# Splitting the last sub-block's output projection, row finish and store into two column halves on separate PSUM banks

A Trainium2 kernel in raw Bass, reviewed for correctness before it was run.

## The reference

~~~python
import numpy as np
import jax
import jax.numpy as jnp
def _softmax(x, axis=-1):
    return jax.nn.softmax(x, axis=axis)
def _gelu(x):
    return jax.nn.gelu(x, approximate=True)
def _silu(x):
    return jax.nn.silu(x)
def _sigmoid(x):
    return jax.nn.sigmoid(x)
def _layernorm(x, axis=-1, eps=1e-05):
    m = jnp.mean(x, axis=axis, keepdims=True)
    v = jnp.var(x, axis=axis, keepdims=True)
    return (x - m) / jnp.sqrt(v + eps)
def _scatter_add(tgt, idx, src, axis=0):
    return tgt.at[idx].add(src)
def _segment_sum(src, seg, n):
    return jax.ops.segment_sum(src, seg, n)
kernel_name = 'mk_adaln_ffn_d1_seqx_r8_79b45e'
def setup_inputs(seed: int=0):
    np.random.seed(seed)
    _w = jnp.asarray
    def _rec_inputs():
        import jax
        import jax.numpy as jnp
        _rk = jax.random.key(seed)
        x = 7.22e-05 + 1 * jax.random.normal(jax.random.fold_in(_rk, 1), (128, 32, 512), jnp.float32)
        _lenS = 32 - jax.random.randint(jax.random.fold_in(_rk, 7), (128,), 0, max(1, 32 // 4) + 1, jnp.int32)
        _lenS2 = 32 - jax.random.randint(jax.random.fold_in(_rk, 8), (128,), 0, max(1, 32 // 4) + 1, jnp.int32)
        itok_B_2_6 = jax.random.randint(jax.random.fold_in(_rk, 11), (128,), 2, 7, jnp.int32)
        return (x, itok_B_2_6)
    x, itok_B_2_6 = _rec_inputs()
    def _L0_cond_setup():
        import jax, jax.numpy as jnp
        import numpy as np
        B, N, H, F = (4, 64, 512, 1376)
        L, R, RANK = (1, 16, 16)
        SCALE = 0.5
        key = jax.random.key(seed)
        ks = jax.random.split(key, 12)
        nrm = lambda k, shape, fan: jax.random.normal(k, shape, jnp.float32) * fan ** (-0.5)
        inp = {'x': jax.random.normal(ks[0], (B, N, H), jnp.float32), 'W_gate': nrm(ks[1], (F, H), H), 'W_up': nrm(ks[2], (F, H), H), 'W_down': nrm(ks[3], (H, F), F), 'A_gate': nrm(ks[4], (L, R, RANK, H), H), 'B_gate': nrm(ks[5], (L, R, F, RANK), RANK), 'A_up': nrm(ks[6], (L, R, RANK, H), H), 'B_up': nrm(ks[7], (L, R, F, RANK), RANK), 'A_down': nrm(ks[8], (L, R, RANK, F), F), 'B_down': nrm(ks[9], (L, R, H, RANK), RANK), 'lora_indices': jax.random.randint(ks[10], (B,), 0, R), 'layer_idx': 0}
        return inp
    _L0_cond_all = _L0_cond_setup()
    _L0_cond_in = {k: v for k, v in _L0_cond_all.items() if k in ('W_gate', 'W_up', 'W_down', 'A_gate', 'B_gate', 'A_up', 'B_up', 'A_down', 'B_down')}
    del _L0_cond_all
    def _L0_ffn_setup():
        import jax, jax.numpy as jnp
        import numpy as np
        QUANT_LEVELS = jnp.array([-1.5, -0.5, 0.5, 1.5], dtype=jnp.float32)
        EPS = 1e-05
        key = jax.random.key(seed)
        k1, k2, k3 = jax.random.split(key, 3)
        B, S, D_IN, D_OUT = (4, 256, 512, 512)
        x = jax.random.normal(k1, (B, S, D_IN), dtype=jnp.float32)
        weight_2bit = jax.random.randint(k2, (D_OUT, D_IN), 0, 4, dtype=jnp.int32)
        weight_scale = jnp.ones((1,), dtype=jnp.float32)
        bias = jax.random.normal(k3, (D_OUT,), dtype=jnp.float32)
        return {'x': x, 'weight_2bit': weight_2bit, 'weight_scale': weight_scale, 'bias': bias}
    _L0_ffn_all = _L0_ffn_setup()
    _L0_ffn_in = {k: v for k, v in _L0_ffn_all.items() if k in ('weight_2bit', 'weight_scale', 'bias')}
    del _L0_ffn_all
    return {'x': x, 'itok_B_2_6': itok_B_2_6, 'L0_cond_W_gate': _L0_cond_in['W_gate'], 'L0_cond_W_up': _L0_cond_in['W_up'], 'L0_cond_W_down': _L0_cond_in['W_down'], 'L0_cond_A_gate': _L0_cond_in['A_gate'], 'L0_cond_B_gate': _L0_cond_in['B_gate'], 'L0_cond_A_up': _L0_cond_in['A_up'], 'L0_cond_B_up': _L0_cond_in['B_up'], 'L0_cond_A_down': _L0_cond_in['A_down'], 'L0_cond_B_down': _L0_cond_in['B_down'], 'L0_ffn_weight_2bit': _L0_ffn_in['weight_2bit'], 'L0_ffn_weight_scale': _L0_ffn_in['weight_scale'], 'L0_ffn_bias': _L0_ffn_in['bias']}
def reference(x, itok_B_2_6, L0_cond_W_gate, L0_cond_W_up, L0_cond_W_down, L0_cond_A_gate, L0_cond_B_gate, L0_cond_A_up, L0_cond_B_up, L0_cond_A_down, L0_cond_B_down, L0_ffn_weight_2bit, L0_ffn_weight_scale, L0_ffn_bias):
    import jax
    import jax.numpy as jnp
    def _L0_cond_ref(x, W_gate, W_up, W_down, A_gate, B_gate, A_up, B_up, A_down, B_down, lora_indices, layer_idx):
        import jax, jax.numpy as jnp
        import numpy as np
        B, N, H, F = (4, 64, 512, 1376)
        L, R, RANK = (1, 16, 16)
        SCALE = 0.5
        def lora_add(base, inp, A, B):
            Ab = A[layer_idx][lora_indices]
            Bb = B[layer_idx][lora_indices]
            t = jnp.einsum('bri,bni->bnr', Ab, inp)
            return base + jnp.einsum('bor,bnr->bno', Bb, t) * SCALE
        gate = lora_add(jnp.einsum('bnh,fh->bnf', x, W_gate), x, A_gate, B_gate)
        up = lora_add(jnp.einsum('bnh,fh->bnf', x, W_up), x, A_up, B_up)
        act = jax.nn.silu(gate) * up
        down = lora_add(jnp.einsum('bnf,hf->bnh', act, W_down), act, A_down, B_down)
        return down
    def _L0_ffn_ref(x, weight_2bit, weight_scale, bias):
        import jax, jax.numpy as jnp
        import numpy as np
        QUANT_LEVELS = jnp.array([-1.5, -0.5, 0.5, 1.5], dtype=jnp.float32)
        EPS = 1e-05
        x_abs_max = jnp.clip(jnp.max(jnp.abs(x), axis=-1, keepdims=True), EPS)
        x_norm = x / x_abs_max
        weight_float = QUANT_LEVELS[weight_2bit]
        out = jnp.einsum('bsd,od->bso', x_norm, weight_float)
        out = out * (x_abs_max * weight_scale)
        out = out + bias
        return out
    x = x + _L0_ffn_ref(_L0_cond_ref(x, L0_cond_W_gate, L0_cond_W_up, L0_cond_W_down, L0_cond_A_gate, L0_cond_B_gate, L0_cond_A_up, L0_cond_B_up, L0_cond_A_down, L0_cond_B_down, itok_B_2_6, 0), L0_ffn_weight_2bit, L0_ffn_weight_scale, L0_ffn_bias)
    return x
_drawn_inputs = setup_inputs
def setup_inputs(seed=0):
    import zlib
    import numpy as np
    out = dict(_drawn_inputs(seed))
    spreads = {}
    factors = {}
    for name, (base, spread) in spreads.items():
        noise = np.random.default_rng([zlib.crc32(name.encode()), seed]).standard_normal(out[name].shape)
        drawn = base * np.exp(spread * noise) if base else spread * noise
        out[name] = jnp.asarray(drawn.astype(out[name].dtype))
    for name, factor in factors.items():
        out[name] = (out[name] * factor).astype(out[name].dtype)
    return out
~~~

## The kernel before

This version passed the check below.

Parts that the change does not touch are left out, as marked.

~~~python
from contextlib import ExitStack
import numpy as np
import concourse.bass as bass
from concourse import mybir
F32 = mybir.dt.float32
F32R = mybir.dt.float32r
I32 = mybir.dt.int32
BF16 = mybir.dt.bfloat16
ALU = mybir.AluOpType
ACT = mybir.ActivationFunctionType
AX_X = mybir.AxisListType.X
P = 128
TOKENS = 4096
SEQ = 32
TILE = 256
TILES = TOKENS // TILE
BATCH = TOKENS // SEQ
ENTRIES = TILE // SEQ
SUBS = TILE // P
H = 512
KC = H // P
FF = 1376
FC = -(-FF // P)
FIRST_WIDTH = FF - (FC - 1) * P
WIDTHS = [FIRST_WIDTH] + (FC - 1) * [P]
STARTS = [sum(WIDTHS[:f]) for f in range(FC + 1)]
RANK = 16
LORAS = 16
SCALE = 0.5
PAIR = 2 * RANK
STACK = 3 * PAIR
WIDE = 2 * TILE
WIDE_TILES = TOKENS // WIDE
WIDE_ENTRIES = WIDE // SEQ
WIDE_SUBS = WIDE // P
EPS = 1e-5
AGU = 2 * KC * RANK
FIRST = 6
ROW = 2 * FF + H
PIECES = [(0, FIRST), (FIRST, FC)]
# ... lines 41 to 43 left out
WARM_UP = (11, 18)
MAXIMA_STEPS = 9
FIRST_HALF_A = ((0, 3, 6), (1, 4, 7), (2, 5))
FIRST_HALF_B = ((8, 11, 14), (9, 12, 15), (10, 13))
FROM_POOL = 16 * len(FIRST_HALF_A[2])
WQ_FROM = FC - KC
# ... lines 50 to 53 left out
def build(nc, x_tok, x_feat, lora_index, places, pair_masks, w_gu, w_down, w_2bit, a_gu, a_down, b_rows,
          scale_col, bias_rows,
          block_mask_in, identity_in, out):
    with ExitStack() as ctx:
        def sb(name, shape, dt=F32):
            return ctx.enter_context(nc.sbuf_tensor(name, shape, dt))
        def ps(name, shape):
            return ctx.enter_context(nc.psum_tensor(name, shape, F32))
        def sem(name):
            return ctx.enter_context(nc.semaphore(name))
# ... lines 64 to 84 left out
        with ExitStack() as general_only:
            def gsb(name, shape, dt=F32R):
                return general_only.enter_context(nc.sbuf_tensor(name, shape, dt))
            def gps(name, shape):
                return general_only.enter_context(nc.psum_tensor(name, shape, F32))
# ... lines 90 to 120 left out
        pp_up = ps("pp_up", [P, 512])
        free_a_raw = a_raw[:, 2:, :].rearrange("p e n -> p (e n)")
        adp_raw = free_a_raw[:, 0:2 * FC * RANK].rearrange("p (e n) -> p e n", e=2)
        pair_identity = free_a_raw[:, 2 * FC * RANK:2 * FC * RANK + P]
        group_max = maxima[:, 0:WIDE_ENTRIES]
        by_group = maxima[0:SEQ, WIDE_ENTRIES:5 * WIDE_ENTRIES].rearrange("p (g c) -> p g c", g=KC)
        token_max = maxima[0:SEQ, 5 * WIDE_ENTRIES:6 * WIDE_ENTRIES]
        token_rinv = maxima[:, 6 * WIDE_ENTRIES:7 * WIDE_ENTRIES]
        t_full = b_raw[2 * PAIR:STACK, 0:2 * WIDE].rearrange("p (g t) -> p g t", g=2)
        bdp_raw = b_raw[STACK:P, 0:H]
        mask_gu = b_raw[STACK:P, H:H + WIDE]
        mask_d = b_raw[STACK:P, 2 * H:2 * H + WIDE]
        td_full = b_raw[STACK:P, 3 * H:3 * H + WIDE]
        td_lo_part = b_raw[STACK:P, 4 * H:4 * H + WIDE]
        hidden = rows[:, 0:KC, :]
        def scratch_columns(n):
            return more_rows[:, n, :]
        def last_norm(s):
            return x_raw[:, s * KC:(s + 1) * KC, :].rearrange("p e n -> p (e n)")
        def half_columns(half):
            return (0, WIDE) if half is None else (half * TILE, (half + 1) * TILE)
        def last_entries(eng, s, rows_from):
            return [(at, wide_entry_at(eng, WIDE_TILES - 1, (s * P + at) // SEQ)) for at in rows_from]
        def store_last(eng, s, entries):
            eng.wait_ge(out_ready, WIDE_SUBS * (WIDE_TILES - 1) + s + 1)
            for at, entry in entries:
                eng.dma_start(out[bass.ds(entry, 1), :, :].rearrange("a t n -> (a t) n"),
                              res_rows(s)[at:at + SEQ, :]).then_inc(stored_rows[s], 16)
        def res_rows(s):
            return rows[:, 4 + s, :] if s < 2 else more_rows[:, s - 2, :]
        mask_columns = wgu_first[:, 0, :, :, FIRST_WIDTH:P].rearrange("p k g c -> p (k g) c")
        identity_columns = wgu_first[:, 1, 0:2, :, FIRST_WIDTH:P].rearrange("p k g c -> p (k g) c")
        block_mask = mask_columns.bitcast(F32)
        general_identity = identity_columns.bitcast(F32)
        dt_last = [dt_split, t_split[:, :, :, :].rearrange("p a g t -> p a (g t)")
                   .rearrange("p a (k t) -> p a k t", k=KC)]
        ps_last = [ps_misc[:, :], ps_gate[:, 0, :]]
        t_psum = ps_misc[:, :].rearrange("p (g t) -> p g t", g=2)
        td_psum = ps_td[:, 0:TILE]
        index_in = sem("index_in")
        plan_cleared = sem("plan_cleared")
        plan_steps = sem("plan_steps")
        columns_ready = sem("columns_ready")
        one_hot_ready = sem("one_hot_ready")
        run_column_ready = sem("run_column_ready")
        plan_gathered = sem("plan_gathered")
        run_gathered = sem("run_gathered")
        run_subtracted = sem("run_subtracted")
        loras_ready = sem("loras_ready")
        entries_ready = sem("entries_ready")
        plan_ready = sem("plan_ready")
        run_ready = sem("run_ready")
# ... lines 173 to 298 left out
        def load_a(eng, idx, e, done):
            eng.dma_start(a_raw[:, e, :], a_gu[bass.ds(idx, 1), :, :].rearrange("a p n -> (a p) n")).then_inc(done, 16)
        def load_wgu(eng, f):
            at, n = chunk_gu(f)
# ... lines 303 to 305 left out
        def load_wd(eng, f):
            n = wd_turn(f)
            if f >= 2:
                eng.wait_ge(wd_lo, f - 1 if f <= WQ_FROM else f)
            eng.dma_start(stage_d[0:WIDTHS[f], n % 2, :], w_down[STARTS[f]:STARTS[f + 1], :]
                          ).then_inc(wd_in[n % 2], 16)
        def store(eng, tile, rows_from=(0, SEQ, 2 * SEQ, 3 * SEQ)):
            for s in range(SUBS):
                eng.wait_ge(out_ready, SUBS * tile + s + 1)
                for at in rows_from:
                    entry = entry_at(eng, tile, (s * P + at) // SEQ)
                    eng.dma_start(out[bass.ds(entry, 1), :, :].rearrange("a t n -> (a t) n"),
                                  out_rows[at:at + SEQ, s, :]).then_inc(stored, 16)
        def store_wide(eng, tile, s, rows_from=(0, SEQ, 2 * SEQ, 3 * SEQ)):
            entries = [wide_entry_at(eng, tile, (s * P + at) // SEQ) for at in rows_from]
            eng.wait_ge(out_ready, WIDE_SUBS * tile + s + 1)
            for at, entry in zip(rows_from, entries):
                eng.dma_start(out[bass.ds(entry, 1), :, :].rearrange("a t n -> (a t) n"),
                              res_rows(s)[at:at + SEQ, :]).then_inc(stored_rows[s], 16)
        def pair_flag(eng):
            eng.wait_ge(plan_ready, 1)
# ... lines 327 to 337 left out
        def last_bank(s):
            return (ps_misc, pp_gate, pp_up, ps_td)[s][:, :]
        def last_dt(s):
            if s == 1:
                return tp_split[:, :, :].rearrange("p a (k t) -> p a k t", k=KC)
# ... lines 343 to 347 left out
        def _(sp):
# ... lines 349 to 389 left out
            def general_program():
# ... lines 391 to 439 left out
                sp.wait_ge(wq_ready, KC)
                load_residual(0)
                with sp.Fori(2, TILES) as tile:
                    idx = tile_loras(tile)
                    load_x(tile)
                    sp.wait_ge(a_ready, tile)
                    gather_a(idx)
                    rows_used(tile, 0)
                    gather_b(idx, 0)
                    gather_ad(ad_raw, idx, 0)
                    store(sp, tile - 2)
                    rows_used(tile, 1)
                    gather_b(idx, 1)
                    gather_ad(ad_raw, idx, 1)
                    sp.wait_ge(bd_ready, tile)
                    gather_bd(idx)
                    sp.wait_ge(stored, 16 * ENTRIES * (tile - 1))
                    load_residual(tile - 1)
                store(sp, TILES - 2)
                sp.wait_ge(stored, 16 * ENTRIES * (TILES - 1))
                load_residual(TILES - 1)
                store(sp, TILES - 1, (0, SEQ))
                sp.wait_ge(stored, 16 * ENTRIES * TILES)
                for s in range(WIDE_SUBS):
                    sp.sem_inc(stored_rows[s], 16 * 4 * WIDE_TILES)
            def pair_loras(tile):
                return [lora_at(sp, 2 * tile, 0), lora_at(sp, 2 * tile + 1, ENTRIES - 1)]
            def load_wide_x(tile, first_entry=0, end=WIDE_ENTRIES):
                sp.wait_ge(x_lo, KC * tile)
                for e in range(first_entry, end):
                    load_wide_x_entry(sp, tile, e)
            def load_mask(tile, mask, done):
                run = sp.value_load(plan_run[:, bass.ds(tile, 1)])
                sp.dma_start(mask, pair_masks[bass.ds(run, 1), :, :].rearrange("a p n -> (a p) n")
                             ).then_inc(done, 16)
            def gather_pair_bd(idx):
                gather_rows(bdp_raw, idx, 2 * FF, ROW, bd_in)
            def load_wide_residual(tile, s):
                if not (isinstance(tile, int) and tile == 0):
                    sp.wait_ge(stored_rows[s], 16 * 4 * tile)
                for at in range(0, P, SEQ):
                    e = (s * P + at) // SEQ
                    sp.dma_start(res_rows(s)[at:at + SEQ, :], x_tok[bass.ds(wide_entry_at(sp, tile, e), 1), :, :]
                                 .rearrange("a t n -> (a t) n")).then_inc(res_in[s], 16)
            def residual_behind_scratch(tile):
                entries = [wide_entry_at(sp, tile, e) for e in range(2 * P // SEQ, WIDE_ENTRIES)]
                sp.wait_ge(norm_ready, KC * tile + KC)
                for n, entry in enumerate(entries):
                    s, at = 2 + n * SEQ // P, n * SEQ % P
# ... lines 489 to 493 left out
            def pair_program():
# ... lines 495 to 550 left out
                with sp.Fori(2, WIDE_TILES) as tile:
# ... lines 552 to 570 left out
                    for s in (2, 3):
                        sp.wait_ge(stored_rows[s], 16 * 4 * (tile - 1))
                    sp.sem_inc(scratch_free, 1)
                    pair_rows_used(tile, 1)
# ... lines 575 to 577 left out
                load_mask(WIDE_TILES - 1, mask_d, mask_d_in)
                residual_behind_scratch(WIDE_TILES - 2)
                for s in range(WIDE_SUBS):
                    store_wide(sp, WIDE_TILES - 2, s)
                    if s > 0:
                        load_wide_residual(WIDE_TILES - 1, s - 1)
                load_wide_residual(WIDE_TILES - 1, WIDE_SUBS - 1)
                entries = [last_entries(sp, s, (0, SEQ, 2 * SEQ, 3 * SEQ) if s < 2 else (0, SEQ))
                           for s in range(WIDE_SUBS)]
                for s in range(WIDE_SUBS):
                    store_last(sp, s, entries[s])
            sp.dma_start(idx_places, lora_index).then_inc(index_in, 16)
            sp.dma_start(number_places, places).then_inc(index_in, 16)
            sp.wait_ge(loras_ready, 2)
            load_a(sp, lora_at(sp, 0, 0), 0, first_a_in)
            sp.wait_ge(entries_ready, 2)
            for e in FIRST_HALF_A[0]:
                load_x_entry(sp, 0, e)
            flag = pair_flag(sp)
            with sp.If(flag == 1):
                pair_program()
            with sp.Else():
                general_program()
            for s in range(WIDE_SUBS):
                sp.wait_ge(stored_rows[s], 16 * 4 * WIDE_TILES)
        @block.gpsimd
        def _(pool):
            def split_a(tile):
                pool.wait_ge(t_done, tile)
                pool.wait_ge(a_in, 16 * ENTRIES * (tile + 1))
                for k in range(KC):
                    pool.tensor_tensor(a_split_chunk(0, k), a_raw_chunk(k, ENTRIES),
                                       ones[:, :, None, None].to_broadcast([P, 2, ENTRIES, RANK]), ALU.mult
                                       ).then_inc(a_hi, 1)
                for k in range(KC):
                    pool.wait_ge(a_hi, KC * tile + k + 1)
                    last = pool.tensor_tensor(a_split_chunk(1, k), a_raw_chunk(k, ENTRIES),
                                              a_split_chunk(0, k).bitcast(F32), ALU.subtract)
                last.then_inc(a_ready, 1)
            def split_bd(tile):
                if not (isinstance(tile, int) and tile == 0):
                    pool.wait_ge(blocks_done, SUBS * tile)
                pool.wait_ge(bd_in, 16 * ENTRIES * (tile + 1))
                pool.tensor_tensor(bd_split[:, 0, :], bd_raw, ones[:, :].to_broadcast([P, H]), ALU.mult
                                   ).then_inc(bd_hi, 1)
                pool.wait_ge(bd_hi, tile + 1)
                pool.tensor_tensor(bd_split[:, 1, :], bd_raw, bd_split[:, 0, :].bitcast(F32), ALU.subtract
                                   ).then_inc(bd_ready, 1)
            def add_residual(tile):
                pool.wait_ge(xres_in, 16 * ENTRIES * (tile + 1))
                for s in range(SUBS):
                    pool.wait_ge(ffn_biased, SUBS * tile + s + 1)
                    pool.tensor_tensor(out_rows[:, s, :], x_res[:, s, :], out_rows[:, s, :], ALU.add
                                       ).then_inc(out_ready, 1)
            def place_mask_and_identity():
                pool.wait_ge(mask_in, 32)
                for columns, at in ((mask_columns, 0), (identity_columns, TILE)):
                    n = columns.shape[1]
                    pool.tensor_tensor(columns, bd_raw[:, at:at + n * SEQ].rearrange("p (e t) -> p e t", t=SEQ),
                                       ones[:, :, None].to_broadcast([P, n, SEQ]), ALU.mult).then_inc(mask_ready, 1)
            def general_program():
                place_mask_and_identity()
# ... lines 640 to 669 left out
            def add_bias_to_residual(tile):
                for s in range(WIDE_SUBS):
                    if isinstance(tile, int) and tile == WIDE_TILES - 1 and s == 2:
                        pool.wait_ge(td_ready, WIDE_TILES + 1)
                    pool.wait_ge(res_in[s], 16 * 4 * (tile + 1))
                    pool.tensor_tensor(res_rows(s), res_rows(s), bias[:, :], ALU.add).then_inc(res_biased, 1)
            def pair_program():
                for e in FIRST_HALF_B[1]:
# ... lines 678 to 687 left out
                add_bias_to_residual(WIDE_TILES - 2)
                pool.wait_ge(res_biased, WIDE_SUBS * (WIDE_TILES - 1))
                split_pair_bd(WIDE_TILES - 1)
                add_bias_to_residual(WIDE_TILES - 1)
# ... lines 692 to 707 left out
        def _(act):
# ... lines 709 to 733 left out
            def split_hi_transposed(tile, s, ps_block, dt=dt_split):
                act.wait_ge(transposed, SUBS * tile + s + 1)
                if dt is dt_split and (s > 0 or not (isinstance(tile, int) and tile == 0)):
                    act.wait_ge(ffn_done, SUBS * tile + s)
                nc.scalar.activation(dt[:, 0, :, :], ps_block.rearrange("p (k t) -> p k t", k=KC),
                                     ACT.Copy).then_inc(dt_hi, 1)
# ... lines 740 to 842 left out
            def hi_t(tile):
                act.wait_ge(t_masked, tile + 1)
                for first_row, done in ((2 * PAIR, t_hi), (0, t_hi_again)):
                    nc.scalar.activation(tp_split[first_row:first_row + PAIR, :, :], t_full, ACT.Copy
                                         ).then_inc(done, 1)
            def copy_td_part(tile, half=None):
                a, b = half_columns(half)
                act.wait_ge(td_done, FC * (tile + 1))
                nc.scalar.activation(td_lo_part[:, a:b], ps_td[PAIR:2 * PAIR, a:b], ACT.Copy).then_inc(td_copied, 1)
            def hi_td(tile, half=None):
                a, b = half_columns(half)
                act.wait_ge(td_masked, tile + 1 + (half or 0))
# ... lines 855 to 876 left out
            def drain(tile, h):
                act.wait_ge(blocks_done, KC * tile + h + 1)
                nc.scalar.activation(hidden[:, h, :], pp_down[:, h, :], ACT.Copy).then_inc(drained, 1)
            def drain_last(half, h):
                a, b = half_columns(half)
                act.wait_ge(blocks_done, KC * (WIDE_TILES - 1) + half * KC + h + 1)
                nc.scalar.activation(hidden[:, h, a:b], pp_down[:, h, a:b], ACT.Copy).then_inc(drained, 1)
            def normalise_last(s):
                act.wait_ge(rinv_ready, s + 1)
# ... lines 886 to 891 left out
            def hi_norm(tile, s, dt):
                act.wait_ge(norm_ready, KC * tile + KC)
                if s > 0:
                    act.wait_ge(ffn_done, WIDE_SUBS * tile + s)
                nc.scalar.activation(dt[:, 0, :, :], hidden[:, :, s * P:(s + 1) * P], ACT.Copy).then_inc(dt_hi, 1)
            def first_tile():
# ... lines 898 to 992 left out
        def _(dve):
# ... lines 994 to 1041 left out
            def split_lo_transposed(tile, s, ps_block, dt=dt_split):
                dve.wait_ge(dt_hi, SUBS * tile + s + 1)
                nc.vector.tensor_tensor(dt[:, 1, :, :], ps_block.rearrange("p (k t) -> p k t", k=KC),
                                        dt[:, 0, :, :].bitcast(F32), ALU.subtract).then_inc(dt_lo, 1)
            def mask_t(tile):
                dve.wait_ge(t_done, tile + 1)
# ... lines 1048 to 1055 left out
            def mask_down_lora(tile):
                dve.wait_ge(td_done, FC * (tile + 1))
                td_entries = td_psum.rearrange("p (e t) -> p e t", e=ENTRIES)
                nc.vector.tensor_tensor(td_entries, td_entries, block_mask, ALU.mult).then_inc(td_masked, 1)
            def split_lo_down_lora(tile):
                dve.wait_ge(td_masked, tile + 1)
# ... lines 1062 to 1065 left out
            def scale_and_bias(tile, s, ps_block):
                dve.wait_ge(xres_in, 16 * ENTRIES * (tile + 1))
                dve.wait_ge(ffn_scaled, SUBS * (tile + 1))
                dve.wait_ge(ffn_done, SUBS * tile + s + 1)
                nc.vector.scalar_tensor_tensor(out_rows[:, s, :], ps_block, ascale[:, s:s + 1], bias[:, :],
                                               ALU.mult, ALU.add).then_inc(ffn_biased, 1)
            def gate_times_up(tile, f):
                w = WIDTHS[f]
                dve.wait_ge(silu_done, FC * tile + f + 1)
                dve.wait_ge(up_done, FC * tile + f + 1)
                nc.vector.tensor_tensor(act_full[0:w, f % 2, :], ps_up[0:w, f % 2, 0:TILE],
                                        act_full[0:w, f % 2, :], ALU.mult).then_inc(act_done, 1)
            def split_lo_act(tile, f):
                w = WIDTHS[f]
# ... lines 1080 to 1134 left out
            def make_plan():
# ... lines 1136 to 1144 left out
                then(red(rank_col, compared, AX_X, ALU.add))
                ts(one_hot, number_places[:, 0:BATCH], rank_col, None, ALU.is_equal).then_inc(one_hot_ready, 1)
                then(ts(run_key, idx_places[:, BATCH:BATCH + 1], float(BATCH), BATCH - 0.5, ALU.mult, ALU.add))
                then(ts(run_compared, keys[:, 0:BATCH], run_key, None, ALU.is_lt))
# ... lines 1149 to 1161 left out
                then(red(most_changes, tile_changes, AX_X, ALU.max))
                ts(plan_flag, most_changes, 1.0, None, ALU.is_le).then_inc(plan_ready, 1)
                then(red(run_count, run_compared, AX_X, ALU.add))
                nc.vector.tensor_copy(run_column, run_count).then_inc(run_column_ready, 1)
            def find_runs():
# ... lines 1167 to 1170 left out
                dve.wait_ge(run_subtracted, 1)
                nc.vector.tensor_scalar(plan_run, run_rows, float(WIDE_ENTRIES), None, ALU.min).then_inc(run_ready, 1)
            def general_program():
                run_tile(0, True)
# ... lines 1175 to 1185 left out
                nc.vector.tensor_tensor(out_rows[:, 0, :], x_res[:, 0, :], out_rows[:, 0, :], ALU.add
                                        ).then_inc(out_ready, 1)
                scale_and_bias(TILES - 1, 1, ps_last[1])
                dve.wait_ge(ffn_biased, SUBS * TILES)
                nc.vector.tensor_tensor(out_rows[:, 1, :], x_res[:, 1, :], out_rows[:, 1, :], ALU.add
                                        ).then_inc(out_ready, 1)
            def lo_x(tile, k):
                dve.wait_ge(x_hi, KC * tile + k + 1)
# ... lines 1194 to 1229 left out
            def lo_t(tile):
                dve.wait_ge(t_hi, tile + 1)
                nc.vector.tensor_tensor(tp_split[PAIR:2 * PAIR, :, :], t_full,
                                        tp_split[2 * PAIR:STACK, :, :].bitcast(F32), ALU.subtract).then_inc(t_lo, 1)
            def mask_td(tile, half=None):
                a, b = half_columns(half)
                dve.wait_ge(td_copied, tile + 1 + (half or 0))
# ... lines 1237 to 1240 left out
                nc.vector.tensor_tensor(td_full[:, a:b], td_full[:, a:b], mask_d[:, a:b], ALU.mult
                                        ).then_inc(td_masked, 1)
            def lo_td(tile, half=None):
                a, b = half_columns(half)
                dve.wait_ge(td_hi, tile + 1 + (half or 0))
# ... lines 1246 to 1281 left out
            def row_scales(tile):
                for g in range(KC):
                    nc.vector.tensor_scalar(ascale[g * SEQ:(g + 1) * SEQ, :], token_max[:, g:WIDE_ENTRIES:KC],
                                            wscale[0:SEQ, :], None, ALU.mult).then_inc(ffn_scaled, 1)
            def spread_rinv(tile):
                over_rows, turned = scratch_columns(0), scratch_columns(1)
# ... lines 1288 to 1293 left out
            def scales_last(s):
# ... lines 1295 to 1297 left out
                dve.wait_ge(last_amax, 2 * s + 1)
                nc.vector.tensor_scalar(amax[:, s:s + 1], amax[:, s:s + 1], EPS, None, ALU.max).then_inc(last_amax, 1)
                dve.wait_ge(last_amax, 2 * s + 2)
                nc.vector.reciprocal(rinv[:, s:s + 1], amax[:, s:s + 1]).then_inc(rinv_ready, 1)
                nc.vector.tensor_tensor(ascale[:, s:s + 1], amax[:, s:s + 1], wscale[:, :], ALU.mult
                                        ).then_inc(ffn_scaled, 1)
            def lo_transposed_last(s):
                dve.wait_ge(dt_hi, WIDE_SUBS * (WIDE_TILES - 1) + s + 1)
                nc.vector.tensor_tensor(last_dt(s)[:, 1, :, :], pp_down[:, s, :].rearrange("p (k t) -> p k t", k=KC),
                                        last_dt(s)[:, 0, :, :].bitcast(F32), ALU.subtract).then_inc(dt_lo, 1)
            def lo_norm(tile, s, dt):
                dve.wait_ge(dt_hi, WIDE_SUBS * tile + s + 1)
                nc.vector.tensor_tensor(dt[:, 1, :, :], hidden[:, :, s * P:(s + 1) * P], dt[:, 0, :, :].bitcast(F32),
                                        ALU.subtract).then_inc(dt_lo, 1)
            def finish_rows(tile, s, ps_block):
                dve.wait_ge(res_biased, WIDE_SUBS * tile + s + 1)
                dve.wait_ge(ffn_scaled, WIDE_SUBS * (tile + 1))
                dve.wait_ge(ffn_done, WIDE_SUBS * tile + s + 1)
                nc.vector.scalar_tensor_tensor(res_rows(s), ps_block, ascale[:, s:s + 1], res_rows(s),
                                               ALU.mult, ALU.add).then_inc(out_ready, 1)
            def first_tile():
                for k in range(KC):
# ... lines 1320 to 1365 left out
                ad(tile, 0)
                multiply(tile, 0)
                lo_act(tile, 0)
                multiply(tile, 1)
                lo_b(tile, 2)
                lo_act(tile, 1)
                ad(tile, 1)
                feature_maxima(tile - 1)
                for f in range(2, FC):
                    multiply(tile, f)
                    if f < FC - 1:
                        lo_b(tile, f + 1)
                        lo_act(tile, f)
                        ad(tile, f)
                    if f == 2:
                        token_maxima(tile - 1)
                        spread_rinv(tile - 1)
                        for h in range(KC):
                            normalise_chunk(tile - 1, h)
                        row_scales(tile - 1)
                    if f in (2, 4, 6, 8):
                        lo_norm(tile - 1, f // 2 - 1, dtp_split)
                    if f in (3, 5, 7, 9):
                        finish_rows(tile - 1, f // 2 - 1, ps_misc[:, :])
            def last_rows():
                tile = WIDE_TILES - 1
                lo_act(tile, FC - 1)
                ad(tile, FC - 1)
                for half in range(2):
                    mask_td(tile, half)
                for half in range(2):
                    lo_td(tile, half)
                for s in range(3):
                    scales_last(s)
                lo_transposed_last(0)
                scales_last(3)
                for s in range(1, WIDE_SUBS):
                    lo_transposed_last(s)
                    finish_rows(tile, s - 1, pp_down[:, s - 1, :])
                finish_rows(tile, WIDE_SUBS - 1, pp_down[:, WIDE_SUBS - 1, :])
            def pair_program():
                first_tile()
                with dve.Fori(1, WIDE_TILES) as tile:
                    next_tile(tile)
                last_rows()
            make_plan()
            split_lo_wgu(0)
            find_runs()
            split_lo_wgu(1)
            flag = pair_flag(dve)
            with dve.If(flag == 1):
                pair_program()
            with dve.Else():
                general_program()
        @block.tensor
        def _(pe):
            HI, LO = 0, 1
            PASSES = [(HI, HI), (LO, HI), (HI, LO)]
            def lora_a(tile):
                pe.wait_ge(a_ready, tile + 1)
                for g in range(2):
                    for n, (ws, xp) in enumerate(PASSES):
                        for k in range(KC):
                            last = nc.tensor.matmul(ps_misc[:, g * TILE:(g + 1) * TILE],
# ... lines 1430 to 1512 left out
            def ffn_block(tile, s, ps_block, dt=dt_split):
                pe.wait_ge(wq_ready, KC)
                pe.wait_ge(dt_lo, SUBS * tile + s + 1)
                for part in (HI, LO):
                    for k in range(KC):
                        last = nc.tensor.matmul(ps_block, dt[:, part, k, :], wq[:, k, :],
                                                start=(part == HI and k == 0), stop=(part == LO and k == KC - 1))
                last.then_inc(ffn_done, 1)
            def run_tile(tile, first):
                if first:
# ... lines 1523 to 1568 left out
            def main(ps_out, f, g, k, part, wpart, columns=(0, WIDE), start=False, stop=False):
# ... lines 1570 to 1572 left out
                return nc.tensor.matmul(ps_out[0:m, a:b], w, xw[:, part, k, a:b], start=start, stop=stop)
            def chunk_main(ps_out, f, g, used=None):
                for k in range(KC):
                    main(ps_out, f, g, k, HI, HI, start=(k == 0))
# ... lines 1577 to 1661 left out
                        if half == 1 and h == 1:
                            turn_back(0)
                            turn_back(1)
            def turn_back(s):
                pe.wait_ge(drained, KC * (WIDE_TILES - 1) + KC * (s // 2 + 1))
                for h in range(KC):
                    last = nc.tensor.transpose(last_bank(s)[:, h * P:(h + 1) * P], hidden[:, h, s * P:(s + 1) * P],
                                               pair_identity)
                last.then_inc(turned_back, 1)
            def transposes_last(s):
                pe.wait_ge(last_norm_ready, s + 1)
                if s == 0:
                    pe.wait_ge(drained, KC * (WIDE_TILES - 1) + 2 * KC)
                for k in range(KC):
                    last = nc.tensor.transpose(pp_down[:, s, k * P:(k + 1) * P], last_norm(s)[:, k * P:(k + 1) * P],
                                               pair_identity)
                last.then_inc(transposed, 1)
            def ffn(tile, s, ps_block, dt):
                pe.wait_ge(dt_lo, WIDE_SUBS * tile + s + 1)
                for part in (HI, LO):
                    for k in range(KC):
                        last = nc.tensor.matmul(ps_block, dt[:, part, k, :], wq[:, k, :],
                                                start=(part == HI and k == 0), stop=(part == LO and k == KC - 1))
                last.then_inc(ffn_done, 1)
            def rest_of_tile(tile, first):
                for f in range(2, FC):
                    if first:
                        pe.wait_ge(wgu_lo, f + 1)
                    pe.wait_ge(silu_done, FC * tile + (1 if f == 2 else f))
                    chunk_main(pp_gate, f, 0)
                    pe.wait_ge(b_lo, FC * tile + f + 1)
                    pe.wait_ge(b_hi_again, FC * tile + f + 1)
                    lora_b(pp_gate, f, 0, gate_done)
                    pe.wait_ge(act_done, FC * tile + (1 if first and f == 2 else f))
                    chunk_main(pp_up, f, 1, x_used if f == FC - 1 else None)
                    lora_b(pp_up, f, 1, up_done)
                    if f == 2:
                        td(tile, 0)
                    td(tile, f - 1)
                    if first:
                        pe.wait_ge(wd_lo, f)
                    wide_down(tile, f - 1)
                    if first and f == FC - 1:
                        pe.wait_ge(wd_lo, FC)
                        pe.wait_ge(wq_ready, KC)
                    if not first and f in (3, 5, 7, 9):
                        s = f // 2 - 1
                        if s > 0:
                            pe.wait_ge(out_ready, WIDE_SUBS * tile - WIDE_SUBS + s)
                        ffn(tile - 1, s, ps_misc[:, :], dtp_split)
            def first_tile():
# ... lines 1713 to 1721 left out
                td(tile - 1, FC - 1)
                wide_down(tile - 1, FC - 1)
                chunk_main(ps_misc, 1, 0)
                lora_b_both(tile, 0, pp_gate, pp_up)
                down_first_and_lora(tile - 1)
                pe.wait_ge(act_done, FC * tile + 1)
                chunk_main(pp_up, 1, 1)
                lora_b_both(tile, 1, ps_misc, pp_up)
                rest_of_tile(tile, False)
            def pair_program():
                warm_up(1)
                first_tile()
                with pe.Fori(1, WIDE_TILES) as tile:
                    next_tile(tile)
                tile = WIDE_TILES - 1
                td(tile, FC - 1)
                wide_down(tile, FC - 1)
                down_first_last()
                turn_back(2)
                turn_back(3)
                for s in range(WIDE_SUBS):
                    transposes_last(s)
                    if s > 0:
                        ffn(tile, s - 1, pp_down[:, s - 1, :], last_dt(s - 1))
                ffn(tile, WIDE_SUBS - 1, pp_down[:, WIDE_SUBS - 1, :], last_dt(WIDE_SUBS - 1))
                pe.wait_ge(stored_rows[2], 16 * 4 * WIDE_TILES)
            pe.wait_ge(columns_ready, 2)
            pe.wait_ge(one_hot_ready, 1)
            nc.tensor.matmul(ps_plan, plan_columns, one_hot, start=True, stop=True).then_inc(plan_gathered, 1)
            warm_up(0)
            flag = pair_flag(pe)
            pe.wait_ge(run_column_ready, 1)
            nc.tensor.matmul(ps_run, run_column, one_hot, start=True, stop=True).then_inc(run_gathered, 1)
            with pe.If(flag == 1):
                pair_program()
            with pe.Else():
                general_program()
def kernel(x, itok_B_2_6, L0_cond_W_gate, L0_cond_W_up, L0_cond_W_down, L0_cond_A_gate, L0_cond_B_gate,
           L0_cond_A_up, L0_cond_B_up, L0_cond_A_down, L0_cond_B_down, L0_ffn_weight_2bit, L0_ffn_weight_scale,
           L0_ffn_bias):
    import concourse.bacc as bacc
    from concourse.bass_utils import run_bass_kernel_spmd
    a = np.asarray
    x_tok = a(x).reshape(BATCH, SEQ, H)
    x_feat = x_tok.reshape(BATCH, SEQ, KC, P).transpose(0, 3, 2, 1).reshape(BATCH, P, KC * SEQ)
    def by_chunk(gate, up):
        return [np.stack([gate[..., a:b], up[..., a:b]], axis=-2) for a, b in zip(STARTS, STARTS[1:])]
    wt = [a(w).T.reshape(KC, P, FF).transpose(1, 0, 2) for w in (L0_cond_W_gate, L0_cond_W_up)]
    w_gu = np.concatenate([c.reshape(P, -1) for c in by_chunk(*wt)], axis=1)
# ... lines 1771 to 1796 left out
    for name, v in [("x_tok", x_tok), ("x_feat", x_feat), ("lora_index", index_rows),
# ... lines 1798 to 1803 left out
        args.append(nc.dram_tensor(name, v.shape, mybir.dt.from_np(v.dtype), kind="ExternalInput").ap())
    args.append(nc.dram_tensor("out", (BATCH, SEQ, H), F32, kind="ExternalOutput").ap())
# ... lines 1806 to 1809 left out
~~~

## The change

The tail of the pair program ends in a serial chain for its final 128 rows: the projection matmuls, the scale-and-residual step, then the store. The change cuts that chain into two halves of 256 columns, so that the first half can be finished and stored while the second is still being multiplied. The second half goes to a `pp_down` bank that an earlier sub-block has already left, so TensorE and VectorE stay on different banks. The completion counts for the last row group rise to cover the additional stores.

~~~diff
--- before.py
+++ after.py
@@ -141,12 +141,14 @@
             return (0, WIDE) if half is None else (half * TILE, (half + 1) * TILE)
         def last_entries(eng, s, rows_from):
             return [(at, wide_entry_at(eng, WIDE_TILES - 1, (s * P + at) // SEQ)) for at in rows_from]
         def store_last(eng, s, entries):
-            eng.wait_ge(out_ready, WIDE_SUBS * (WIDE_TILES - 1) + s + 1)
-            for at, entry in entries:
-                eng.dma_start(out[bass.ds(entry, 1), :, :].rearrange("a t n -> (a t) n"),
-                              res_rows(s)[at:at + SEQ, :]).then_inc(stored_rows[s], 16)
+            for half in range(2 if s == WIDE_SUBS - 1 else 1):
+                a, b = half_columns(half if s == WIDE_SUBS - 1 else None)
+                eng.wait_ge(out_ready, WIDE_SUBS * (WIDE_TILES - 1) + s + half + 1)
+                for at, entry in entries:
+                    eng.dma_start(out[bass.ds(entry, 1), :, a:b].rearrange("a t n -> (a t) n"),
+                                  res_rows(s)[at:at + SEQ, a:b]).then_inc(stored_rows[s], 16)
         def res_rows(s):
             return rows[:, 4 + s, :] if s < 2 else more_rows[:, s - 2, :]
         mask_columns = wgu_first[:, 0, :, :, FIRST_WIDTH:P].rearrange("p k g c -> p (k g) c")
         identity_columns = wgu_first[:, 1, 0:2, :, FIRST_WIDTH:P].rearrange("p k g c -> p (k g) c")
@@ -460,9 +462,9 @@
                 load_residual(TILES - 1)
                 store(sp, TILES - 1, (0, SEQ))
                 sp.wait_ge(stored, 16 * ENTRIES * TILES)
                 for s in range(WIDE_SUBS):
-                    sp.sem_inc(stored_rows[s], 16 * 4 * WIDE_TILES)
+                    sp.sem_inc(stored_rows[s], 16 * 4 * (WIDE_TILES + (1 if s == WIDE_SUBS - 1 else 0)))
             def pair_loras(tile):
                 return [lora_at(sp, 2 * tile, 0), lora_at(sp, 2 * tile + 1, ENTRIES - 1)]
             def load_wide_x(tile, first_entry=0, end=WIDE_ENTRIES):
                 sp.wait_ge(x_lo, KC * tile)
@@ -598,9 +600,9 @@
                 pair_program()
             with sp.Else():
                 general_program()
             for s in range(WIDE_SUBS):
-                sp.wait_ge(stored_rows[s], 16 * 4 * WIDE_TILES)
+                sp.wait_ge(stored_rows[s], 16 * 4 * (WIDE_TILES + (1 if s == WIDE_SUBS - 1 else 0)))
         @block.gpsimd
         def _(pool):
             def split_a(tile):
                 pool.wait_ge(t_done, tile)
@@ -1386,8 +1388,16 @@
                     if f in (2, 4, 6, 8):
                         lo_norm(tile - 1, f // 2 - 1, dtp_split)
                     if f in (3, 5, 7, 9):
                         finish_rows(tile - 1, f // 2 - 1, ps_misc[:, :])
+            def finish_last_columns(half):
+                tile, s = WIDE_TILES - 1, WIDE_SUBS - 1
+                a, b = half_columns(half)
+                if half == 0:
+                    dve.wait_ge(res_biased, WIDE_SUBS * tile + s + 1)
+                dve.wait_ge(ffn_done, WIDE_SUBS * tile + s + 1 + half)
+                nc.vector.scalar_tensor_tensor(res_rows(s)[:, a:b], pp_down[:, s - 2 * half, a:b], ascale[:, s:s + 1],
+                                               res_rows(s)[:, a:b], ALU.mult, ALU.add).then_inc(out_ready, 1)
             def last_rows():
                 tile = WIDE_TILES - 1
                 lo_act(tile, FC - 1)
                 ad(tile, FC - 1)
@@ -1401,9 +1411,10 @@
                 scales_last(3)
                 for s in range(1, WIDE_SUBS):
                     lo_transposed_last(s)
                     finish_rows(tile, s - 1, pp_down[:, s - 1, :])
-                finish_rows(tile, WIDE_SUBS - 1, pp_down[:, WIDE_SUBS - 1, :])
+                for half in range(2):
+                    finish_last_columns(half)
             def pair_program():
                 first_tile()
                 with dve.Fori(1, WIDE_TILES) as tile:
                     next_tile(tile)
@@ -1682,8 +1693,21 @@
                     for k in range(KC):
                         last = nc.tensor.matmul(ps_block, dt[:, part, k, :], wq[:, k, :],
                                                 start=(part == HI and k == 0), stop=(part == LO and k == KC - 1))
                 last.then_inc(ffn_done, 1)
+            def ffn_last_columns(half):
+                tile, s = WIDE_TILES - 1, WIDE_SUBS - 1
+                a, b = half_columns(half)
+                if half == 0:
+                    pe.wait_ge(dt_lo, WIDE_SUBS * tile + s + 1)
+                else:
+                    pe.wait_ge(out_ready, WIDE_SUBS * tile + 2)
+                for part in (HI, LO):
+                    for k in range(KC):
+                        last = nc.tensor.matmul(pp_down[:, s - 2 * half, a:b], last_dt(s)[:, part, k, :],
+                                                wq[:, k, a:b], start=(part == HI and k == 0),
+                                                stop=(part == LO and k == KC - 1))
+                last.then_inc(ffn_done, 1)
             def rest_of_tile(tile, first):
                 for f in range(2, FC):
                     if first:
                         pe.wait_ge(wgu_lo, f + 1)
@@ -1742,9 +1766,10 @@
                 for s in range(WIDE_SUBS):
                     transposes_last(s)
                     if s > 0:
                         ffn(tile, s - 1, pp_down[:, s - 1, :], last_dt(s - 1))
-                ffn(tile, WIDE_SUBS - 1, pp_down[:, WIDE_SUBS - 1, :], last_dt(WIDE_SUBS - 1))
+                for half in range(2):
+                    ffn_last_columns(half)
                 pe.wait_ge(stored_rows[2], 16 * 4 * WIDE_TILES)
             pe.wait_ge(columns_ready, 2)
             pe.wait_ge(one_hot_ready, 1)
             nc.tensor.matmul(ps_plan, plan_columns, one_hot, start=True, stop=True).then_inc(plan_gathered, 1)
~~~

## The check

The check is the build for the chip, then a run in the instruction-level simulator with its race detector on. The run must end, and the outputs must be finite and agree with the reference within bounds. The ways it can end:

A. it passes
B. a data race: two accesses to the same memory (SBUF, PSUM or DRAM) that nothing orders, a PSUM bank conflict among them
C. a semaphore race: a wait that different increments can meet, or an increment or clear that is not ordered with a wait and can change what the wait sees
D. deadlock or hang: instructions wait on each other for ever, whether the build finds the cycle, the simulator stops, or the run times out
E. NaN or inf turns up in an output or on the way
F. wrong values: finite, but they differ from the reference by more than the check allows
G. a read of memory that was never written or still holds another tile's data, or an access out of bounds
H. the build refuses the kernel: no space, an operand or instruction that the hardware rules do not allow, or a check of the builder such as low-precision accumulation
I. the chip stops the program with an error

## The review, before the run

Constants: `WIDE_TILES` = 8, `WIDE_SUBS` = 4, `TILE` = 256, `WIDE` = H = 512. In the tail `tile` = 7 and `s` = 3, so the base count is 28.

**PSUM bank 3 (half 0).** `pp_down[:, 3, 0:256]` previously held the transposes of s = 3. ScalarE reads them and increments `dt_hi`. VectorE waits on that, reads them in `lo_transposed_last(3)` and increments `dt_lo`. TensorE waits `dt_lo >= 32` before the first `start=True` matmul. This is the same order as the old full-width `ffn`.

**PSUM bank 1 (half 1).** `pp_down[:, s - 2 * half, a:b]` gives bank 1, columns 256:512.
- Its last reader is `finish_rows(7, 1, pp_down[:, 1, :])`, which raises `out_ready` from 29 to 30.
- TensorE waits `out_ready >= WIDE_SUBS * tile + 2` = 30, so the read is finished.
- ScalarE's earlier read of bank 1 precedes `ffn(1)` through `dt_hi` and `dt_lo`.
- While half 1 is multiplied, VectorE can only be on bank 2 (`finish_rows` for s = 2) or bank 3 (half 0), so no bank is shared.
- By the Trainium skill's PSUM page, `first_mm` clears written bits over the whole bank. No open group or later read needs the other columns of either bank.

**Deadlock.** TensorE's new wait needs `finish_rows(1)`, which needs `ffn_done >= 30` from `ffn(1)`. That is issued before `transposes_last(3)` and before the new function. VectorE reaches it in the s = 2 trip, and nothing there depends on half 1. There is no cycle.

**`ffn_done`.** `ffn` for s = 0..2 takes it to 31, and the halves take it to 32 and 33. `finish_last_columns` waits `28 + 4 + half`, which is 32 then 33.

**`out_ready`.** It reaches 31 after s = 2, then 32 and 33. `store_last` waits `28 + s + half + 1`, which is 32 and 33 for s = 3. For s < 3 it runs once with the old value, and `half_columns(None)` is (0, 512), the same range as before.

**Dropped waits.** `finish_last_columns` has no `ffn_scaled` wait, but the preceding `finish_rows` calls on the same engine already waited for 32. Half 1 also relies on half 0's `res_biased >= 32` on that engine. TensorE's half 1 relies on half 0's `dt_lo` wait, and nothing in view writes `last_dt(3)` or `wq` afterwards.

**`stored_rows[3]`.** Seven tiles give 7·64 = 448. The last tile now issues four row groups by two halves, 128 more, for 576 in total. The final wait is 16·4·9 = 576. The general branch adds 576 with `sem_inc`, so both branches meet the shared wait. `sp` handles rows `(0, SEQ)`. The other two groups belong to a caller not shown, which doubles automatically if it uses `store_last`. TensorE's final wait is on index 2, whose total is still 512.

**SBUF overlap.** The half-0 stores read `res_rows(3)[..., 0:256]` while VectorE writes columns 256:512. These are disjoint bytes in each partition. Each store waits for the `out_ready` increment of its own half.

**DRAM overlap.** The two stores of one entry are unordered but write disjoint columns: 1 KiB runs at a 2 KiB pitch. An exact footprint comparison sees no overlap. One that used only bounding intervals would.

**Shapes and numerics.** `out[ds(entry, 1), :, a:b]` still merges `(a t)`, because the outer stride 16384 is 32·512. The matmul is 128 by 256 from `wq[:, k, a:b]`, with the same float32r operands and the same K order, so values do not change. `ascale[:, 3:4]` applies to both halves. Every PSUM column that is read was written by its own `start=True` group.

**Least trusted place.** The raised total on `stored_rows[3]` deserves the least trust. An unshown engine that still waited for 512 on it could be released by an arbitrary mix of half stores, and an unshown store that bypassed `store_last` would leave the final wait short. The generic `eng` argument and the balanced old count make both unlikely.

A 86%, B 4%, C 3%, D 3%, E 0.5%, F 1%, G 1%, H 1%, I 0.5%.

Forecast: A.

## The result

The version passed the check. It also gave the right result on a Trainium2 chip.

## Which parts matter

Each of these was run through the same check:

- the change without its part at lines 145 to 148 (from `eng.wait_ge(out_ready, WIDE_SUBS * (WIDE_TILES - 1) + s + 1)`) of the kernel before: failed with a data race ("RaceCondition: Single-core race (core 0) / READ(more_rows) without proper synchronization with prior op WRITE(more_rows) which is DVE instruction #814, but this READ is only synchronized with DVE instructions through #813. The current op is SDMA packets on HWDGE queue of Activation (qActDynamicHW) engines 0,1,2,3,4,5,6,7,8,9,10,11,12,13,14,15 (#13 on engine 0). / Prior Instruction I-4863 : DVE TensorScalarPtr wait:S[ffn_done]>=33 out=[dt.float32@more_rows_set+768:[[1024, 128], [1, 256]]] in=[dt.float32@pp_down_set+768:[[2048, 128], [1, 256]], dt.float32@")
- the change without its part at lines 1686 to 1746 (from `def rest_of_tile(tile, first):`) of the kernel before: deadlocked ("DeadlockException: Deadlock detected! / simulate(): machine quiescent with 6 timeline(s) still parked — deadlock: /   core 0 I-4885: parked on SemWait { wait: SyncWait { sync_type: semaphore, id: 196, ant_name: Some("ffn_done"), wait_mode: sem_ge_imm, wait_value: Some(33), wait_reg: None }, receive_overhead_ns: 7 }")

## Why

The two halves hold because each link of the tail chain has its own count, and each engine waits for the count of the half it touches.

**Store of the last row group.** `res_rows(3)` is `more_rows[:, 1, :]`. VectorE raises `out_ready` to 32 after columns 0:256 and to 33 after columns 256:512. `eng.wait_ge(out_ready, WIDE_SUBS * (WIDE_TILES - 1) + s + half + 1)` gives 32 and 33 for s = 3, and each store reads only `a:b`.

The run without this part decides the point. The old store waits for 32 and reads the whole row, so it was ordered only "through #813", while the second half is instruction #814. That write is at `more_rows_set+768`, which is 512 + 256: the second half of `more_rows[:, 1, :]`.

The racing read was on the Activation queue. The change edits nothing else that could alter such a store, so ScalarE's last stores go through `store_last` too and are split in the same way.

**`ffn_done`.** The earlier blocks bring it to 31, and the two calls of `ffn_last_columns` bring it to 32 and 33. VectorE waits `WIDE_SUBS * tile + s + 1 + half`, again 32 and 33.

The run without the TensorE part shows the need. In code order, TensorE there issues its single full-width `ffn` for s = 3, which takes the count to 32, and then only waits on `stored_rows[2]`. VectorE's second `finish_last_columns` comes after the first and waits for 33. No instruction is left to raise it, and the tool names that wait.

**PSUM banks.** `pp_down[:, s - 2 * half, a:b]` puts half 0 in bank 3 and half 1 in bank 1. The race message confirms the second read at `pp_down_set+768`, bank 1, columns 256 on. While TensorE multiplies half 1, VectorE may be reading bank 3, or bank 2 for s = 2, but not bank 1.

Bank 1's last reader is `finish_rows` for s = 1, which raises `out_ready` to 30. TensorE waits for exactly that: `pe.wait_ge(out_ready, WIDE_SUBS * tile + 2)`. A constant of 1 would have left that order to another chain alone: half 0 has already waited for `dt_lo` at 32, which comes from `lo_transposed_last(3)`, and VectorE issues that after `finish_rows` for s = 1. Keeping half 1 in bank 3 would have let TensorE and VectorE use one bank at once, which the Trainium skill's PSUM page lists as a collision even for different columns. Neither variant was run.

**No cycle.** TensorE's new wait depends on `finish_rows` for s = 1, which depends on `ffn` for s = 1. That `ffn` is issued before `transposes_last(3)`, hence before the new function.

**Completion totals.** `stored_rows[3]` collects 448 from seven tiles. The last tile adds four row groups by two halves by 16, or 128, making 576, the final wait's value. Had the wait stayed at 512, it could have been met with some half stores still in flight; this was not run. TensorE's wait on index 2 stays at 512, since that group is still stored once.

**What is not settled.** The logs show the pair branch executing. No log shown comes from the general branch, so its increment of 576 rests on arithmetic. The bank-1 wait and the raised totals were not left out by themselves. The buffers behind `last_dt(3)` are defined in lines left out. No timing is shown, so nothing says whether the split saves time.

## On a chip

The version also gave the right result on a Trainium2 chip, so its result there is not open. In general a simulator pass does not fix the relative timing of engines; the skill's PSUM page says colliding accesses to one bank raise an error and can return wrong data, and here the bank split and the `out_ready` wait in the code keep them apart. One correct chip run says nothing about the general branch if the same inputs were used.

## The review in hindsight

The review forecast A and was right. The deciding steps were the counts: `ffn_done` "which is 32 then 33" and `out_ready` 32 and 33 against the `store_last` waits. The two runs with a part left out failed at exactly these two links. The bank step was also sound: the printed operand at `pp_down_set+768` matches its reading of bank 1, columns 256:512.

One place it left open was the caller that stores the other two row groups, which "doubles automatically if it uses `store_last`". The race message settles it, since the read it names is on the Activation queue and the race disappears once `store_last` is split. The review could not see those lines and gave the doubt a fair weight.

No real flaw stands out. It did not note that half 0's `dt_lo` wait already puts TensorE behind `finish_rows` for s = 1 in VectorE's program order. It could also have said that the general branch's total would probably not be exercised by inputs that take the pair branch.

## What to carry to other kernels

When one step at the end of a chain is split in two, follow the added increment through every engine in that chain: recount the waits of producer, consumer, store and final wait, so that each value is reached and covers the part that the wait guards. The runs show both failures: a consumer split without its producer parks for ever when its second half waits for a count that no instruction is left to raise, and a store left whole with its old wait reads a half that nothing has ordered before it. When the second half moves to a PSUM bank used earlier, name the bank's last reader and check that the wait's value is the one which that reader's increment produces.
